# Transformer layer: gated recurrence, attention and top-2 expert routing with layer norms

A Trainium2 kernel in raw Bass, and a series of changes to it. Each change is traced through the code, then its result is given.

The kernel normalises 64 token tiles of 128 rows, runs a gated recurrence over sequences of 256 steps, then attention, then a mixture of eight experts with two picked per token. Each engine has its own instruction stream, and 16 groups of four tiles pass between engines through SBUF buffers and PSUM banks that alternate between two slots. Named semaphores order everything: the vector engine computes moments, the Pool engine takes the power of -0.5 and splits the expert weights into fp16 high and low parts, the tensor engine transposes and multiplies, and the scalar engine evacuates banks. Routed rows are scattered to `xs` in DRAM, processed in blocks of 256 rows, stored to `ys`, and gathered back into `gat` by indirect DMAs issued from the Pool queue. The vector engine then combines the two gathered rows of each token with the residual, and the sync engine stores the result.

## The inputs

The reference program's inputs, by name, type and shape:

~~~text
L0_attn_x: float32 [32, 256, 128]
L0_attn_W_hg: float32 [384, 128]
L0_attn_b_hg: float32 [384]
L0_attn_W_out: float32 [128, 192]
L0_attn_b_out: float32 [128]
L0_attn_h0: float32 [192]
L0_ffn_ln1_g: float32 [128]
L0_ffn_ln1_b: float32 [128]
L0_ffn_ln2_g: float32 [128]
L0_ffn_ln2_b: float32 [128]
L0_ffn_Wq: float32 [128, 128]
L0_ffn_Wk: float32 [128, 128]
L0_ffn_Wv: float32 [128, 128]
L0_ffn_Wo: float32 [128, 128]
L0_ffn_Wg: float32 [128, 8]
L0_ffn_W1: float32 [8, 128, 512]
L0_ffn_b1: float32 [8, 512]
L0_ffn_W2: float32 [8, 512, 128]
L0_ffn_b2: float32 [8, 128]
~~~

## The kernel

This version passes the check below. Parts that the changes do not touch are left out, as marked.

~~~python
from contextlib import ExitStack
import numpy as np
import concourse.bass as bass
from concourse import mybir
ALU = mybir.AluOpType
ACT = mybir.ActivationFunctionType
AX = mybir.AxisListType
F32 = mybir.dt.float32
F16 = mybir.dt.float16
I32 = mybir.dt.int32
U32 = mybir.dt.uint32
P = 128
D = 128
NB, SL = 32, 256
T = NB * SL
NT = T // P
NG = NT // 4
DI = 192
HC = DI // 2
H, DH = 16, 8
NE, F = 8, 512
FC = F // P
BS = 256
# ... lines 24 to 29 left out
NBLK = BLK0[-1]
HN, HBLK = TILE0[1], BLK0[1]
EPS = 1e-5
MUL = 32.0
BIG = 3.0e38
C_ID = 0
C_MASK = C_ID + P
C_TRI = C_MASK + 5
C_KEY = C_TRI + P
C_END = C_KEY + NE
# ... lines 40 to 61 left out
def layer_kernel(nc, x, w_hg, b_hg, w_out, b_out, h0, g1, be1, g2, be2, wq, wk, wv, wo, wg, w1, b1,
# ... lines 63 to 65 left out
    xs = nc.dram_tensor("expert_in", (NBLK * BS, D), F32, kind="Internal").ap()
    ys = nc.dram_tensor("expert_out", (NBLK * BS, D), F32, kind="Internal").ap()
    ctx = ExitStack()
    with ctx:
        def sb(name, shape, dt=F32):
            return ctx.enter_context(nc.sbuf_tensor(name, shape, dt))
        def sem(name):
            return ctx.enter_context(nc.semaphore(name))
        bank = [ctx.enter_context(nc.psum_tensor(f"bank{k}", [P, 512], F32)) for k in range(8)]
        cst = sb("cst", [P, C_END])
        ident = cst[:, C_ID:C_ID + P]
        mask = [cst[:, C_MASK + j:C_MASK + j + 1] for j in range(5)]
        sel = sb("sel", [P, 5, 4, P], F16)
        blkn = sb("blkn", [1, NBLK])
        ones = sb("ones", [P, P])
        X = sb("X", [P, NT, D])
        HT = sb("HT", [P, T])
        MH = HT[:, :].rearrange("p (n d) -> p n d", d=D)
        Z = sb("Z", [P, NT, D])
        zflat = Z[:, :, :].rearrange("p n d -> p (n d)")
        mom = sb("mom", [P, 4, 6])
        ssum, sdif, sm2, sq = (sb(n, [P, 4]) for n in ("ssum", "sdif", "sm2", "sq"))
        mean, var, vare, rstd, var2, r12 = ([sb(f"{n}{s}", [P, 4]) for s in range(2)] for n in
                                            ("mean", "var", "vare", "rstd", "var2", "r12"))
        nmr = [sb(f"nmr{s}", [P, 4]) for s in range(2)]
        mhalf = sb("mhalf", [P, 4])
        xh = [sb(f"xh{s}", [P, 4, D]) for s in range(2)]
        whg = sb("whg", [P, 4, HC])
        bhg = sb("bhg", [HC, 4])
        nbg = sb("nbg", [HC, 2])
        wout = sb("wout", [HC + 1, 2, D])
        h0s = sb("h0s", [HC, 2])
        h0g = sb("h0g", [HC, 2])
        h0t = sb("h0t", [HC, 2])
        aff = sb("aff", [P, 4])
        wqk = sb("wqk", [P, 2, D])
        wvo = sb("wvo", [P, 2, D])
        wgs = sb("wgs", [P, NE])
        b1s = sb("b1s", [P, NE * FC])
        b2s = sb("b2s", [P, NE, D])
        wst = [sb(f"wst{s}", [P, F]) for s in range(2)]
        w1h, w1l, w2h, w2l = (sb(n, [P, NE, F], F16) for n in ("w1h", "w1l", "w2h", "w2l"))
        KM = [sb(f"KM{s}", [P, 4, 4, SL], F16) for s in range(2)]
        VA = [sb(f"VA{s}", [P, 2, H, 32]) for s in range(2)]
        arena = sb("arena", [P, 6976])
        at = [0]
        def view(n, dt=F32):
            words = n if dt == F32 else n // 2
            v = arena[:, at[0]:at[0] + words]
            at[0] += words
            assert at[0] <= 6976
            return v if dt == F32 else v.bitcast(dt)
        def flat4(buf):
            return buf[:, :, :].rearrange("p a d -> p (a d)")
        def gate_view(k, s):
            return zflat[0:HC, (2 * k + s) * 1024:(2 * k + s + 1) * 1024].rearrange("p (u t) -> p u t", u=2)
# ... lines 122 to 129 left out
        KA = view(1024, F16).rearrange("p (g t) -> p g t", g=4)
        QA = [v.rearrange("p (g t) -> p g t", g=4) for v in (view(1024, F16), flat4(xh[0]).bitcast(F16))]
        QM = [view(1024, F16).rearrange("p (g t) -> p g t", g=4) for _ in range(2)]
        nmax = view(2 * H).rearrange("p (t h) -> p t h", t=2)
        nmt = [view(SL, F16) for _ in range(2)]
        PT = [view(512) for _ in range(4)]
        CT = view(1024).rearrange("p (g t) -> p g t", g=4)
        rden = view(2 * H).rearrange("p (t h) -> p t h", t=2)
        CN = view(2 * D).rearrange("p (t d) -> p t d", t=2)
        CNT = view(SL)
        at[0] = 0
        MT = [view(512) for _ in range(2)]
# ... lines 142 to 153 left out
        XB = [view(2 * D).rearrange("p (h d) -> p h d", h=2) for _ in range(4)]
# ... lines 155 to 158 left out
        GH = [view(FC * BS, F16) for _ in range(2)]
        GL = [view(FC * BS, F16) for _ in range(2)]
        YB = [view(2 * D).rearrange("p (h d) -> p h d", h=2) for _ in range(2)]
# ... lines 162 to 169 left out
        dve_own = sem("dve_own")
        pool_own = sem("pool_own")
        zero_ready = sem("zero_ready")
        rows_clear = sem("rows_clear")
        ones_ready = sem("ones_ready")
        row_ones = sem("row_ones")
        preset = sem("preset")
        norm1 = sem("norm1")
        rs1 = sem("rs1")
        xh1 = sem("xh1")
        tp1 = sem("tp1")
        xt_ready = sem("xt_ready")
        hg_done = sem("hg_done")
        act_gates = sem("act_gates")
        relu_done = sem("relu_done")
        g_ready = sem("g_ready")
        v_ready = sem("v_ready")
        scan_done = sem("scan_done")
        y_done = sem("y_done")
        x1_ready = sem("x1_ready")
        norm3 = sem("norm3")
        var2_ready = sem("var2_ready")
        rs3 = sem("rs3")
        xh3 = sem("xh3")
        nmr_ready = sem("nmr_ready")
        z_ready = sem("z_ready")
        tp3 = sem("tp3")
        ht_ready = sem("ht_ready")
        htb_ready = sem("htb_ready")
        qk_done = sem("qk_done")
        v_done = sem("v_done")
        hi_ready = sem("hi_ready")
        lo_ready = sem("lo_ready")
        va_ready = sem("va_ready")
        selk_done = sem("selk_done")
        ka_ready = sem("ka_ready")
        km_ready = sem("km_ready")
# ... lines 207 to 237 left out
        exp6 = sem("exp6")
        idx_ready = sem("idx_ready")
        tab_ready = sem("tab_ready")
        route_done = sem("route_done")
        scattered = [sem(f"scattered{k}") for k in range(2)]
        xb_in = [sem(f"xb_in{k}") for k in range(4)]
        tp7 = sem("tp7")
        xmh_ready = sem("xmh_ready")
        xml_ready = sem("xml_ready")
        up_done = sem("up_done")
        gelu_done = sem("gelu_done")
        gl_ready = sem("gl_ready")
        down_done = sem("down_done")
        yb_ready = sem("yb_ready")
        yb_out = [sem(f"yb_out{k}") for k in range(2)]
        gat_in = [sem(f"gat_in{k}") for k in range(NG)]
        comb = sem("comb")
        o_out = [sem(f"o_out{k}") for k in range(2)]
        den_ready = sem("den_ready")
        xm_own = sem("xm_own")
        gh_own = sem("gh_own")
        cmb_own = sem("cmb_own")
        NPAR = 18
        def flat(ap):
            return ap.rearrange("p a d -> p (a d)")
        def tile(buf, n):
            return flat(buf[:, bass.ds(n, 1), :])
        def tiles(buf, i):
            return buf[:, bass.ds(4 * i, 4), :]
        def cols(buf, i, n):
            return buf[:, bass.ds(i * n, n)]
        def used(eng, sem_, n):
            if not isinstance(n, int) or n >= 1:
                eng.wait_ge(sem_, n)
        def two_by_two(eng, n, body, lo=0):
            for i in range(2 * (lo == 0)):
                body(i, i)
            with eng.Fori(max(lo // 2, 1), n // 2) as r:
                for s in range(2):
                    body(2 * r + s, s)
        def peeled(eng, n, body):
            body(1, 1)
            body(2, 0)
            with eng.Fori(1, (n - 2) // 2) as r:
                for s in range(2):
                    body(2 * r + 1 + s, 1 - s)
        def sequences(eng, first, body):
            last = SEQ0[1 if first == 0 else 2] - 1
            body(first, 0, tail=False)
            body(first + 1, 1)
            with eng.Fori(first // 2 + 1, last // 2) as r:
                for s in range(2):
                    body(2 * r + s, s)
            body(last - 1, 0, front=False)
            body(last, 1, front=False, nxt=False)
        def skewed(eng, n, first, second, lo=0):
            first(lo, 0)
            for i in range(2 * (lo == 0)):
                first(i + 1, 1 - i)
                second(i, i)
            with eng.Fori(max(lo // 2, 1), (n - 2) // 2) as r:
                for s in range(2):
                    first(2 * r + s + 1, 1 - s)
# ... lines 301 to 316 left out
        def exists(b):
            return not isinstance(b, int) or 0 <= b < NBLK
        block = ctx.enter_context(nc.Block())
        @block.sync
        def _(sp):
            def par(dst, src):
                sp.dma_start(dst, src).then_inc(params_in, 16)
            def load_x(i, s):
                sp.dma_start(tiles(X, i), x_tok[:, bass.ds(4 * i, 4), :]).then_inc(x_in[s], 16)
            load_x(0, 0)
            sp.dma_start(cst[:, :], const).then_inc(const_in, 16)
            load_x(1, 1)
            par(sel[:, :, :, :].rearrange("p a g c -> p (a g c)"), const_sel)
            par(blkn[:, :], const_blk)
            par(whg[:, :, :], w_hg.rearrange("d (k c) -> d k c", c=HC))
            par(bhg[:, :], b_hg)
            par(wout[0:HC, :, :], w_out.rearrange("(u c) d -> c u d", c=HC))
            par(wout[HC:HC + 1, 1, :], b_out)
            par(h0s[:, :], h0)
            par(aff[:, 0:1], g1)
            par(aff[:, 1:2], be1)
            par(aff[:, 2:3], g2)
            par(aff[:, 3:4], be2)
            par(wqk[:, 0, :], wq)
            par(wqk[:, 1, :], wk)
            par(wvo[:, 0, :], wv)
            par(wvo[:, 1, :], wo)
            par(wgs[:, :], wg)
            par(b1s[:, :], b1)
            par(b2s[:, :, :], b2.rearrange("(a e) d -> a e d", a=1).broadcast_to([P, NE, D]))
            with sp.Fori(1, NG // 2) as r:
                for s in range(2):
                    sp.wait_ge(x_in[s], 16 * r)
                    load_x(2 * r + s, s)
            sp.wait_ge(zero_ready, 1)
            rows = NBLK * BS // P
            xz = xs.rearrange("(p r) d -> p (r d)", r=rows)
            for k in range(rows * D // 512):
                sp.dma_start(xz[:, 512 * k:512 * k + 512], zero).then_inc(rows_clear, 16)
            for k in range(2 * NE):
                if k >= 2:
                    sp.wait_ge(wsplit, 2 * (k - 1))
                e = k % NE
                if k < NE:
                    sp.dma_start(wst[k % 2][:, :], w1[e]).then_inc(wst_in[k % 2], 16)
                else:
                    sp.dma_start(wst[k % 2][:, :].rearrange("p (c f) -> p c f", c=FC),
                                 w2[e].rearrange("(c f) d -> f c d", f=P)).then_inc(wst_in[k % 2], 16)
            def store_block(b, s):
                sp.wait_ge(yb_ready, b + 1)
                sp.dma_start(ys[bass.ds(b * BS, BS), :].rearrange("(h p) d -> p h d", p=P), YB[s])\
                  .then_inc(yb_out[s], 16)
            blocks(sp, 0, lambda b, q: store_block(b, q % 2))
            for i in range(NG):
                sp.wait_ge(comb, i + 1)
                sp.dma_start(out_tok[:, 4 * i:4 * i + 4, :], ob[i % 2]).then_inc(o_out[i % 2], 16)
            for s in range(2):
                sp.wait_ge(o_out[s], 16 * NG // 2)
        @block.gpsimd
        def _(pool):
            nc.gpsimd.memset(zero, 0.0).then_inc(zero_ready, 1)
            nc.gpsimd.memset(mhalf[:, :], -0.5).then_inc(preset, 1)
            nc.gpsimd.memset(ones[:, :], 1.0).then_inc(ones_ready, 1)
            for s in range(2):
                nc.gpsimd.memset(VA[s][:, :, :, :], 0.0).then_inc(pool_own, 1)
            pool.wait_ge(pool_own, 2)
            for s in range(2):
                nc.gpsimd.memset(VA[s][:, :, :, DH:DH + 1], 1.0).then_inc(preset, 1)
            pool.wait_ge(preset, 3)
            def rsqrt(i, s, ready, done):
                pool.wait_ge(ready, i + 1)
                nc.gpsimd.tensor_tensor(rstd[s][:, :], vare[s][:, :], mhalf[:, :], ALU.pow).then_inc(done, 1)
            two_by_two(pool, NG, lambda i, s: rsqrt(i, s, norm1, rs1))
            def values_step(i, s):
                for u in range(2):
                    pool.wait_ge(g_ready, 2 * i + u + 1)
                    nc.gpsimd.tensor_tensor(zg[s][:, u, :], zg[s][:, u, :], hv[s][:, u, :], ALU.mult)\
                        .then_inc(v_ready, 1)
            two_by_two(pool, NG, values_step)
            def rsqrt_twice(i, s):
                used(pool, z_ready, i - 1)
                rsqrt(i, s, norm3, rs3)
                pool.wait_ge(var2_ready, i + 1)
                nc.gpsimd.tensor_tensor(r12[s][:, :], var2[s][:, :], mhalf[:, :], ALU.pow).then_inc(rs3, 1)
            two_by_two(pool, NG, rsqrt_twice)
            def slice_step(b, s):
                nc.gpsimd.tensor_copy(htb[s], cols(HT, b, SL)).then_inc(htb_ready, 1)
            pool.wait_ge(ht_ready, 1)
            pool.wait_ge(rows_clear, 16 * (NBLK * BS // 512))
            slice_step(0, 0)
            slice_step(1, 1)
            def next_slice(b, s):
                pool.wait_ge(v_done, b - 1)
                slice_step(b, s)
            for k in range(2 * NE):
                whi, wlo = (w1h, w1l) if k < NE else (w2h, w2l)
                e, src = k % NE, wst[k % 2][:, :]
                pool.wait_ge(wst_in[k % 2], 16 * (k // 2 + 1))
                nc.gpsimd.tensor_copy(whi[:, e, :], src).then_inc(wsplit, 1)
                pool.wait_ge(wsplit, 2 * k + 1)
                nc.gpsimd.tensor_tensor(wlo[:, e, :], src, whi[:, e, :], ALU.subtract).then_inc(wsplit, 1)
                if k == 4:
                    pool.wait_ge(ht_ready, 2)
                    next_slice(2, 0)
            next_slice(3, 1)
            pool.wait_ge(ht_ready, NG)
            with pool.Fori(2, SEQ0[1] // 2) as r:
                for s in range(2):
                    next_slice(2 * r + s, s)
            def norm5_step(i, s):
                rsqrt(i, s, norm5, rs5)
                nc.gpsimd.tensor_tensor(tiles(X, i), tiles(X, i), tiles(Z, i), ALU.add).then_inc(base_ready, 1)
            def scatter(n):
                for k in range(2):
                    pool.indirect_dma_start(xs, bass.IndirectOffsetOnAxis(idx[:, k, n:n + 1], 0),
                                            MH[:, n, :], None).then_inc(scattered[n // HN], 16)
            two_by_two(pool, GRP0[1], norm5_step)
            pool.wait_ge(lg_done, GRP0[1])
            next_slice(SEQ0[1], 0)
            next_slice(SEQ0[1] + 1, 1)
            pool.wait_ge(mh_ready, GRP0[1])
            pool.wait_ge(idx_ready, 1)
            for n in range(HN):
                scatter(n)
                b = SEQ0[1] + 2 + n // 4
                if n % 4 == 3 and b < NB:
                    next_slice(b, b % 2)
            two_by_two(pool, NG, norm5_step, lo=GRP0[1])
            pool.wait_ge(mh_ready, NG)
            pool.wait_ge(idx_ready, 2)
            for n in range(HN, NT):
                scatter(n)
            pool.wait_ge(base_ready, NG)
            pool.wait_ge(scattered[0], 32 * HN)
            pool.wait_ge(scattered[1], 32 * (NT - HN))
            for part in range(2):
                for s in range(2):
                    pool.wait_ge(yb_out[s], 8 * BLK0[part + 1])
                for n in range(TILE0[part], TILE0[part + 1]):
                    for k in range(2):
                        pool.indirect_dma_start(gat[k][:, n, :], None, ys[0:BS * BLK0[part + 1], :],
                                                bass.IndirectOffsetOnAxis(idx[:, k, n:n + 1], 0))\
                            .then_inc(gat_in[n // 4], 16)
        @block.scalar
        def _(act):
            def copy(dst, src):
                return nc.scalar.activation(dst, src, ACT.Copy)
            def evac1(i, s):
                act.wait_ge(tp1, i + 1)
                copy(cols(HT, i, 512), bank[6 + s][:, :]).then_inc(xt_ready, 1)
            two_by_two(act, NG, evac1)
            act.wait_ge(bias_ready, 1)
            nc.scalar.activation(h0g[:, :], h0s[:, :], ACT.Sigmoid).then_inc(act_gates, 1)
            def gates(i, s):
                used(act, scan_done, 4 * (i - 1))
                for u in range(2):
                    act.wait_ge(hg_done, 2 * i + u + 1)
                    H_, G_ = bank[2 * u][0:HC, :], bank[2 * u + 1][0:HC, :]
# ... lines 475 to 478 left out
            gates(0, 0)
            peeled(act, NG, gates)
            gates(NG - 1, 1)
            def evac3(i, s):
                act.wait_ge(nmr_ready, i + 1)
                for t in range(4):
                    last = nc.scalar.activation(tile(Z, 4 * i + t), tile(X, 4 * i + t), ACT.Identity,
                                                bias=nmr[s][:, t:t + 1], scale=rstd[s][:, t:t + 1])
                last.then_inc(z_ready, 1)
                act.wait_ge(tp3, i + 1)
                nc.scalar.activation(cols(HT, i, 512), bank[6 + s][:, :], ACT.Identity,
                                     bias=aff[:, 1:2], scale=aff[:, 0:1]).then_inc(ht_ready, 1)
            two_by_two(act, NG, evac3)
            def front_hi(n, s):
                act.wait_ge(qk_done, n + 1)
                copy(hi[s], bank[7][:, :]).then_inc(hi_ready, 1)
            def front_ka(n):
                used(act, km_ready, n)
                for half in range(2):
                    act.wait_ge(selk_done, 2 * n + half + 1)
                    nc.scalar.activation(flat(KA[:, 2 * half:2 * half + 2, :]), bank[6 + half][:, :],
                                         ACT.Identity, bias=mask[4]).then_inc(ka_ready, 1)
            def front_qa(n, s):
                for half in range(2):
                    act.wait_ge(selq_done, 2 * n + half + 1)
                    copy(flat(QA[s][:, 2 * half:2 * half + 2, :]), bank[6 + half][:, :]).then_inc(qa_ready, 1)
            def front_qm(n, s, half):
                act.wait_ge(selm_done, 2 * n + half + 1)
                copy(flat(QM[s][:, 2 * half:2 * half + 2, :]), bank[7 - half][:, :]).then_inc(qm_ready, 1)
            def exp_step(b, c):
                act.wait_ge(st_done, 16 * b + c + 1)
                used(act, pv_done, 16 * b + c - 3)
                nc.scalar.activation(PT[c % 4], bank[2 + c % 2][:, :], ACT.Exp, scale=DH ** -0.5)\
                    .then_inc(exp_done, 1)
            def ctx_evac(b, pair):
                act.wait_ge(pv_done, 16 * b + 8 * pair + 8)
                used(act, ctt_done, 2 * b)
                copy(flat(CT[:, 2 * pair:2 * pair + 2, :]), bank[4 + pair][:, :]).then_inc(ct_ready, 1)
# ... lines 517 to 533 left out
            def evac5(i, s):
                act.wait_ge(xh5, i + 1)
                copy(tiles(MH, i), xh[s][:, :, :]).then_inc(mh_ready, 1)
                act.wait_ge(tp5, i + 1)
                used(act, lg_done, i - 1)
                nc.scalar.activation(MT[s], bank[6 + s][:, :], ACT.Identity,
                                     bias=aff[:, 3:4], scale=aff[:, 2:3]).then_inc(mt_ready, 1)
# ... lines 541 to 558 left out
            def load_block(b, q):
                act.dma_start(XB[q], xs[bass.ds(b * BS, BS), :].rearrange("(h p) d -> p h d", p=P))\
                  .then_inc(xb_in[q], 16)
# ... lines 562 to 578 left out
            def experts(b, q):
                if exists(b + 3):
                    x_hi(b + 3, (q + 3) % 4)
                if exists(b + 2):
                    gelu(b + 2, q % 2)
            act.wait_ge(scattered[0], 32 * HN)
            for q in range(4):
                load_block(q, q)
            blocks(act, -3, experts, second_part=lambda: act.wait_ge(scattered[1], 32 * (NT - HN)))
        @block.vector
        def _(dve):
            V = nc.vector
            count = [0]
            for s in range(2):
                V.memset(ot[s][HC:HC + 1, :, :], 1.0).then_inc(row_ones, 1)
            def moments(i, s, buf, base, done):
                k = base + 3 * i
                for t in range(4):
                    last = V.bn_stats(mom[:, t, :], tile(buf, 4 * i + t))
                last.then_inc(dve_own, 1)
                dve.wait_ge(dve_own, k + 1)
                V.tensor_tensor(ssum[:, :], mom[:, :, 1], mom[:, :, 4], ALU.add)
                V.tensor_tensor(sdif[:, :], mom[:, :, 1], mom[:, :, 4], ALU.subtract)
                V.tensor_tensor(sm2[:, :], mom[:, :, 2], mom[:, :, 5], ALU.add).then_inc(dve_own, 1)
                dve.wait_ge(dve_own, k + 2)
                V.tensor_scalar(mean[s][:, :], ssum[:, :], 0.5, None, ALU.mult)
                V.scalar_tensor_tensor(sq[:, :], sdif[:, :], 0.25, sdif[:, :], ALU.mult, ALU.mult)
                V.tensor_scalar(sm2[:, :], sm2[:, :], 1.0 / D, None, ALU.mult).then_inc(dve_own, 1)
                dve.wait_ge(dve_own, k + 3)
                V.tensor_tensor(var[s][:, :], sm2[:, :], sq[:, :], ALU.add)
                V.scalar_tensor_tensor(vare[s][:, :], sm2[:, :], EPS, sq[:, :], ALU.add, ALU.add).then_inc(done, 1)
            def normed(i, s, buf, rs, done, dst=None, src=None):
                for t in range(4):
                    last = V.tensor_scalar(xh[s][:, t, :] if dst is None else tile(dst, 4 * i + t),
                                           tile(buf, 4 * i + t), mean[s][:, t:t + 1],
                                           (src or rstd)[s][:, t:t + 1], ALU.subtract, ALU.mult)
                if done is not None:
                    last.then_inc(done, 1)
            def moments1(i, s):
                dve.wait_ge(x_in[s], 8 * (i - s) + 16)
                moments(i, s, X, 0, norm1)
            def normed1(i, s):
                dve.wait_ge(rs1, i + 1)
                used(dve, tp1, i - 1)
                normed(i, s, X, rs1, xh1)
            skewed(dve, NG, moments1, normed1)
            dve.wait_ge(const_in, 16)
            dve.wait_ge(params_in, 16 * NPAR)
            V.tensor_scalar(nbg[:, :], bhg[:, 2:4], -1.0, None, ALU.mult)
            V.tensor_scalar(h0t[:, :], h0s[:, :], 0.0, None, ALU.max).then_inc(bias_ready, 1)
            own1 = 3 * NG
            dve.wait_ge(act_gates, 1)
            V.scalar_tensor_tensor(h0g[:, :], h0g[:, :], 0.5, h0t[:, :], ALU.min, ALU.add).then_inc(dve_own, 1)
            dve.wait_ge(dve_own, own1 + 1)
            def gates(i, s):
                for u in range(2):
                    dve.wait_ge(act_gates, 2 * i + u + 2)
                    V.tensor_scalar(hv[s][:, u, :], bank[2 * u][0:HC, :], bhg[:, u:u + 1], 0.0,
                                    ALU.add, ALU.max).then_inc(relu_done, 1)
                    dve.wait_ge(relu_done, 2 * i + u + 1)
                    V.scalar_tensor_tensor(hv[s][:, u, :], sh[s][:, u, :], 0.5, hv[s][:, u, :],
                                           ALU.min, ALU.add).then_inc(g_ready, 1)
            def scans(i, s):
                for u in range(2):
                    dve.wait_ge(v_ready, 2 * i + u + 1)
                    for b in range(2):
                        t = slice(SL * b, SL * b + SL)
                        V.tensor_tensor_scan(ot[s][0:HC, u, t], ag[s][:, u, t], zg[s][:, u, t],
                                             h0g[:, u:u + 1], ALU.mult, ALU.add).then_inc(scan_done, 1)
            def add_y(i, s):
                dve.wait_ge(y_done, i + 1)
                V.tensor_tensor(tiles(X, i), bank[4 + s][:, :].rearrange("p (n d) -> p n d", d=D),
                                tiles(X, i), ALU.add).then_inc(x1_ready, 1)
            def recurrence(i, s):
                gates(i, s)
                add_y(i - 1, 1 - s)
                scans(i, s)
            gates(0, 0)
            scans(0, 0)
            peeled(dve, NG, recurrence)
            recurrence(NG - 1, 1)
            add_y(NG - 1, 1)
            def moments3(i, s):
                dve.wait_ge(x1_ready, i + 1)
                moments(i, s, X, own1 + 1, norm3)
                dve.wait_ge(norm3, i + 1)
                V.tensor_scalar(var2[s][:, :], var[s][:, :], 1.0 + EPS, EPS * EPS, ALU.mult, ALU.add)\
                    .then_inc(var2_ready, 1)
            def normed3(i, s):
                dve.wait_ge(rs3, 2 * i + 2)
                used(dve, tp3, i - 1)
                used(dve, z_ready, i - 1)
                V.scalar_tensor_tensor(nmr[s][:, :], mean[s][:, :], -1.0, rstd[s][:, :],
                                       ALU.mult, ALU.mult).then_inc(nmr_ready, 1)
                normed(i, s, X, rs3, xh3, src=r12)
            skewed(dve, NG, moments3, normed3)
            own3 = own1 + 1 + 3 * NG
            def front_lo(n, s):
                dve.wait_ge(hi_ready, n + 1)
                V.scalar_tensor_tensor(lo[s], hi[s], -1.0, bank[7][:, :], ALU.mult, ALU.add)\
                    .then_inc(lo_ready, 1)
            def front_v(n, s):
                dve.wait_ge(v_done, n + 1)
                used(dve, pv_done, 16 * (n - 1))
                V.tensor_copy(VA[s][:, :, :, 0:DH],
                              bank[6][:, 0:2 * D].rearrange("p (k h d) -> p k h d", k=2, d=DH))\
                    .then_inc(va_ready, 1)
            def front_mask(n, s):
                dve.wait_ge(ka_ready, 2 * n + 2)
                used(dve, st_done, 16 * (n - 1))
                for j in range(4):
                    last = V.tensor_scalar(KM[s][:, :, j, :], KA, mask[j], None, ALU.mult)
                last.then_inc(km_ready, 1)
            def max_chunk(n, c):
# ... lines 693 to 697 left out
                if c in (11, 15):
                    half, k = c // 15, H // 2 * (1 + c // 15)
                    dve.wait_ge(nmt_done, 2 * n + half + 1)
                    V.tensor_scalar(nmt[half][0:k, :], bank[6][0:k, 0:SL], 1.0 / MUL, None, ALU.mult)\
                        .then_inc(nmt_ready, 1)
            def tail_norm(m):
                for qt in range(2):
# ... lines 705 to 708 left out
                    V.tensor_tensor(CN[:, qt, :].rearrange("p (h d) -> p h d", d=DH), src[:, :, 0:DH],
                                    rden[:, qt, :, None].broadcast_to([P, H, DH]), ALU.mult)\
                        .then_inc(cn_ready, 1)
            def tail_copy(m):
                dve.wait_ge(cnt_done, m + 1)
                V.tensor_copy(CNT, bank[6][:, 0:SL]).then_inc(cnt_ready, 1)
            def tail_out(m):
                dve.wait_ge(wo_done, m + 1)
                z2 = Z[:, bass.ds(2 * m, 2), :]
                V.tensor_tensor(z2, bank[7][:, 0:2 * D].rearrange("p (n d) -> p n d", d=D), z2, ALU.add)\
                    .then_inc(x3_ready, 1)
            def attention(b, s, front=True, nxt=True, tail=True):
# ... lines 721 to 723 left out
                    max_chunk(n, 0)
                    max_chunk(n, 1)
                if tail:
                    tail_norm(b - 1)
                for c in range(2, 16):
                    if nxt:
                        max_chunk(n, c)
                    if tail and c == 3:
                        tail_copy(b - 1)
                    if tail and c == 4:
                        tail_out(b - 1)
                    if nxt and c == 4:
                        front_v(n, 1 - s)
                    if front and c == 6:
                        front_lo(b + 2, s)
            dve.wait_ge(preset, 3)
            dve.wait_ge(ht_ready, NG)
            def moments5(i, s):
                dve.wait_ge(x3_ready, 2 * i + 2)
                moments(i, s, Z, base5, norm5)
            def normed5(i, s):
                dve.wait_ge(rs5, i + 1)
                used(dve, tp5, i - 1)
                used(dve, mh_ready, i - 1)
                normed(i, s, Z, rs5, xh5)
            k = [own3]
            def step(ins):
                ins.then_inc(dve_own, 1)
                k[0] += 1
                dve.wait_ge(dve_own, k[0])
            def by_tile(v):
                return v.rearrange("p (n e) -> p n e", e=NE)
            def by_expert(v):
                return v.rearrange("p (e n) -> p e n", e=NE)
            def route(part):
# ... lines 759 to 763 left out
                def over_e(v):
                    return v[:, :, None].broadcast_to([P, nt, NE])
                keys = cst[:, None, C_KEY:C_KEY + NE].broadcast_to([P, nt, NE])
                dve.wait_ge(lg_done, GRP0[part + 1])
                dve.wait_ge(ones_ready, 1)
                step(V.tensor_copy(lg, bank[0][:, NE * TILE0[part]:NE * TILE0[part + 1]]))
                for src, oh, m, r in ((lg, oh1, m1, r1), (l2, oh2, m2, r2)):
                    step(V.tensor_reduce(m, by_tile(src), AX.X, ALU.max))
                    step(V.tensor_tensor(by_tile(key), by_tile(src), over_e(m), ALU.is_equal))
                    step(V.tensor_tensor(by_tile(key), by_tile(key), keys, ALU.mult))
                    step(V.tensor_reduce(r, by_tile(key), AX.X, ALU.max))
                    step(V.tensor_tensor(by_tile(oh), by_tile(key), over_e(r), ALU.is_equal))
                    if src is lg:
                        step(V.scalar_tensor_tensor(l2, oh1, -BIG, lg, ALU.mult, ALU.add))
                V.tensor_tensor(dif, m2, m1, ALU.subtract).then_inc(dif_ready, 1)
                step(V.tensor_tensor(by_expert(ohs).rearrange("p e n -> p n e"), by_tile(oh1), by_tile(oh2), ALU.add))
                V.tensor_reduce(tot, by_expert(ohs), AX.X, ALU.add).then_inc(tot_ready, 1)
                step(V.tensor_tensor_scan(cum, ones[:, 0:1].broadcast_to([P, NE * nt]), ohs, 0.0, ALU.mult, ALU.add))
                step(V.tensor_tensor(cum, cum, ohs, ALU.subtract))
                dve.wait_ge(cnt_sum, part + 1)
# ... lines 784 to 802 left out
                step(V.reciprocal(wts[:, 0, of_tiles], w_1))
                V.tensor_tensor(wts[:, 1, of_tiles], w_2, wts[:, 0, of_tiles], ALU.mult).then_inc(route_done, 1)
                for done in (idx_ready, tab_ready, route_done):
                    dve.wait_ge(done, part + 1)
            for part in range(2):
                first, last = SEQ0[part], SEQ0[part + 1] - 1
# ... lines 809 to 819 left out
                tail_out(last)
                base5 = k[0] - 3 * GRP0[part]
                skewed(dve, GRP0[part + 1], moments5, normed5, lo=GRP0[part])
                k[0] += 3 * (GRP0[part + 1] - GRP0[part])
                route(part)
            def x_lo(b, s):
                dve.wait_ge(xmh_ready, b + 1)
                used(dve, xml_ready, b)
                V.tensor_scalar(xm, bank[s][:, 0:BS], aff[:, 2:3], aff[:, 3:4], ALU.mult, ALU.add)\
                    .then_inc(xm_own, 1)
                dve.wait_ge(xm_own, b + 1)
                V.tensor_tensor(xml[s], xm, xmh[s], ALU.subtract).then_inc(xml_ready, 1)
            def split(b, s):
                dve.wait_ge(gelu_done, b + 1)
                used(dve, down_done, b - 1)
                V.tensor_copy(GH[s], G32[s]).then_inc(gh_own, 1)
                dve.wait_ge(gh_own, b + 1)
                V.tensor_tensor(GL[s], G32[s], GH[s], ALU.subtract).then_inc(gl_ready, 1)
            def y_out(b, s):
                e = dve.value_load(blke[0:1, bass.ds(b, 1)], min_val=0, max_val=NE - 1)
                dve.wait_ge(down_done, b + 1)
                used(dve, yb_out[s], 8 * (b - s))
                V.tensor_tensor(YB[s], bank[6 + s][:, 0:2 * D].rearrange("p (h d) -> p h d", d=D),
                                b2s[:, bass.ds(e, 1), :].broadcast_to([P, 2, D]), ALU.add).then_inc(yb_ready, 1)
            def experts(b, q):
                if exists(b + 3):
                    x_lo(b + 3, (q + 1) % 2)
                if exists(b + 1):
                    split(b + 1, (q + 1) % 2)
                if exists(b - 1):
                    y_out(b - 1, (q + 1) % 2)
            blocks(dve, -3, experts)
            y_out(NBLK - 1, 1)
            dve.wait_ge(base_ready, NG)
            for i in range(NG):
                dve.wait_ge(gat_in[i], 32 * 4)
                used(dve, comb, i)
                for t in range(4):
                    n = 4 * i + t
                    last = V.scalar_tensor_tensor(cmb[:, t, :], gat[0][:, n, :], wts[:, 0, n:n + 1],
                                                  X[:, n, :], ALU.mult, ALU.add)
                last.then_inc(cmb_own, 1)
                if i >= 2:
                    dve.wait_ge(o_out[i % 2], 16 * (i // 2))
                dve.wait_ge(cmb_own, i + 1)
                for t in range(4):
                    n = 4 * i + t
                    last = V.scalar_tensor_tensor(ob[i % 2][:, t, :], gat[1][:, n, :], wts[:, 1, n:n + 1],
                                                  cmb[:, t, :], ALU.mult, ALU.add)
                last.then_inc(comb, 1)
        @block.tensor
        def _(pe):
            def mm(dst, lhsT, rhs, start=True, stop=True):
                return nc.tensor.matmul(dst, lhsT, rhs, start=start, stop=stop)
            def transposes(bk, src, done):
                for t in range(4):
                    last = nc.tensor.transpose(bk[:, P * t:P * t + P], src[:, t, :], ident)
                last.then_inc(done, 1)
            pe.wait_ge(const_in, 16)
            def tp1_step(i, s):
                pe.wait_ge(xh1, i + 1)
                used(pe, xt_ready, i - 1)
                transposes(bank[6 + s], xh[s], tp1)
            two_by_two(pe, NG, tp1_step)
            pe.wait_ge(params_in, 16 * NPAR)
            pe.wait_ge(row_ones, 2)
            def hidden_gate(i, s):
                pe.wait_ge(xt_ready, i + 1)
                for u in range(2):
                    used(pe, act_gates, 2 * i + u)
                    used(pe, relu_done, 2 * i + u - 1)
                    mm(bank[2 * u][0:HC, :], whg[:, u, :], cols(HT, i, 512))
                    mm(bank[2 * u + 1][0:HC, :], whg[:, 2 + u, :], cols(HT, i, 512)).then_inc(hg_done, 1)
# ... lines 893 to 902 left out
            def tp3_step(i, s):
                pe.wait_ge(xh3, i + 1)
                used(pe, ht_ready, i - 1)
                transposes(bank[6 + s], xh[s], tp3)
            two_by_two(pe, NG, tp3_step)
            def banks_free(n):
                if n == 0:
                    pe.wait_ge(ht_ready, NG)
                elif n == SEQ0[1]:
                    pe.wait_ge(route_done, 1)
                else:
                    pe.wait_ge(qm_ready, 2 * n)
            def proj_qk(n, s, tail=False):
                pe.wait_ge(htb_ready, n + 1)
                if tail:
                    pe.wait_ge(x3_ready, n - 2)
                mm(bank[7][:, 0:SL], wqk[:, 0, :], htb[s])
                mm(bank[7][:, SL:2 * SL], wqk[:, 1, :], htb[s]).then_inc(qk_done, 1)
            def proj_v(n, s, tail=False, second=False):
# ... lines 922 to 925 left out
                for kt in range(2):
                    last = mm(bank[6][:, P * kt:P * kt + P], htb[s][:, P * kt:P * kt + P], wvo[:, 0, :])
                last.then_inc(v_done, 1)
            def rows(n, parts, bk, half, done):
                for gi in range(2):
                    g = 2 * half + gi
                    for k, (sl, src) in enumerate(parts):
                        last = mm(bk[:, SL * gi:SL * gi + SL], sel[:, sl, g, :], src,
                                  start=k == 0, stop=k == len(parts) - 1)
                last.then_inc(done, 1)
            q_, k_ = slice(0, SL), slice(SL, 2 * SL)
            def sel_k(n, s):
                pe.wait_ge(lo_ready, n + 1)
                used(pe, va_ready, n)
                for half in range(2):
                    rows(n, ((0, hi[s][:, k_]), (1, lo[s][:, k_])), bank[6 + half], half, selk_done)
            def sel_q(n, s):
                for half in range(2):
                    pe.wait_ge(ka_ready, 2 * n + half + 1)
                    rows(n, ((2, hi[s][:, q_]), (3, lo[s][:, q_])), bank[6 + half], half, selq_done)
# ... lines 946 to 1002 left out
            def ctx_n(m):
                pe.wait_ge(cn_ready, 2 * m + 2)
                for qt in range(2):
                    last = nc.tensor.transpose(bank[6][:, P * qt:P * qt + P], CN[:, qt, :], ident)
                last.then_inc(cnt_done, 1)
            def ctx_o(m):
                pe.wait_ge(cnt_ready, m + 1)
                for qt in range(2):
                    last = mm(bank[7][:, P * qt:P * qt + P], CNT[:, P * qt:P * qt + P], wvo[:, 1, :])
                last.then_inc(wo_done, 1)
# ... lines 1013 to 1051 left out
            def tp5_step(i, s):
                pe.wait_ge(xh5, i + 1)
                used(pe, mt_ready, i - 1)
                transposes(bank[6 + s], xh[s], tp5)
            def logits(i, s):
                pe.wait_ge(mt_ready, i + 1)
                for t in range(4):
                    last = mm(cols(bank[0], 4 * i + t, NE), MT[s][:, P * t:P * t + P], wgs[:, :])
                last.then_inc(lg_done, 1)
# ... lines 1061 to 1090 left out
            def block_t(b, q):
                pe.wait_ge(xb_in[q], 4 * (b - q) + 16)
                used(pe, xml_ready, b - 1)
                for h in range(2):
                    last = nc.tensor.transpose(bank[q % 2][:, P * h:P * h + P], XB[q][:, h, :], ident)
                last.then_inc(tp7, 1)
            def expert_of(b):
                return pe.value_load(blke[0:1, bass.ds(b, 1)], min_val=0, max_val=NE - 1)
            def part(w, e, c):
                return w[:, bass.ds(e, 1), P * c:P * c + P].rearrange("p a f -> p (a f)")
# ... lines 1101 to 1122 left out
            def experts(b, q):
                if exists(b + 3):
                    block_t(b + 3, (q + 3) % 4)
                if exists(b + 2):
                    up(b + 2, q % 2)
                if exists(b):
                    down(b, q % 2)
            blocks(pe, -3, experts)
def kernel(**inputs):
# ... lines 1132 to 1161 left out
    args = [nc.dram_tensor(k, v.shape, mybir.dt.from_np(v.dtype), kind="ExternalInput").ap()
            for k, v in arrays.items()]
    args.append(nc.dram_tensor("out", (NB, SL, D), F32, kind="ExternalOutput").ap())
# ... lines 1165 to 1167 left out
~~~

## The check

Each version is built for the chip and then run in the instruction-level simulator with its race detector on. The run must end, and the outputs must be finite and agree with the reference within bounds. A version can fail by a data race (a PSUM bank conflict among them), a semaphore race, a deadlock, NaN or inf, wrong values, a read of memory that it has not written, or a refusal by the build. The simulator fills memory that was never written with NaN and refuses most reads of bytes that still belong to an earlier tile.

## Change 1, to the kernel above

~~~diff
--- before.py
+++ after.py
@@ -453,10 +453,11 @@
                 for s in range(2):
                     pool.wait_ge(yb_out[s], 8 * BLK0[part + 1])
                 for n in range(TILE0[part], TILE0[part + 1]):
+                    done = gat_in[1 + (n - HN) // 4 if part else 0]
                     for k in range(2):
                         pool.indirect_dma_start(gat[k][:, n, :], None, ys[0:BS * BLK0[part + 1], :],
                                                 bass.IndirectOffsetOnAxis(idx[:, k, n:n + 1], 0))\
-                            .then_inc(gat_in[n // 4], 16)
+                            .then_inc(done, 16)
         @block.scalar
         def _(act):
             def copy(dst, src):
~~~

The gather DMAs of the first part now all increment `gat_in[0]`, and those of the second part increment `gat_in[1 + (n - HN) // 4]`. Two things are to be checked: whether each `gat_in[i]` that the vector engine waits on at `32 * 4` reaches that count, and whether that count on `gat_in[i]` means that the four tiles of `gat` read next have landed.

`scatter` indexes two semaphores by `n // HN` up to tile 63, so `HN` is at least 32. The first part sends two gathers per tile to `gat_in[0]`, at least 64 DMAs and a final count of `32 * HN`, 1024 or more. The second part holds at most 32 tiles, so its indices run from 1 to 8 at most. The combine still waits on `gat_in[i]` up to i = 15; from 9 on nothing in this loop raises the count, and those waits stay unmet. They come later in program order than the wait for i = 0.

At i = 0 the vector engine waits for `gat_in[0]` at 128 and then reads tiles 0 to 3. Pool issues the first part's gathers with no wait between them. The Trainium skill ("DMA: Bandwidth & Descriptors") states that sixteen engines each post +1 and that DMAs in flight on one semaphore can fill each other's count. Increments of later tiles can therefore make up 128 while rows of tiles 0 to 3 are missing. The wait does not name the gathers it needs.

Verdict: it fails with a semaphore race.

Result: the version failed with a semaphore race.

~~~text
SemaphoreRace: DVE (I-6475) waits for semaphore $194 gat_in0 >= 128, which can be met by Pool (I-995) (incremented it to 16), Pool (I-998) (incremented it to 32), Pool (I-1001) (incremented it to 48), Pool (I-1004) (incremented it to 64), Pool (I-1007) (incremented it to 80), Pool (I-1010) (incremented it to 96), Pool (I-1013) (incremented it to 112), Pool (I-1016) (incremented it to 128) and also by Pool (I-1253) (incremented it to 1392), Pool (I-1256) (incremented it to 1408), Pool (I-1259) (incremented it to 1424), Pool (I-1262) (incremented it to 1440), Pool (I-1265) (incremented it to 1456), Pool (I-1268) (incremented it to 1472), Pool (I-1271) (incremented it to 1488), Pool (I-1274) (incremented it to 1504): on hardware the wait may pass after either.
~~~

## Change 2, to the kernel above

~~~diff
--- before.py
+++ after.py
@@ -88,6 +88,7 @@
         mean, var, vare, rstd, var2, r12 = ([sb(f"{n}{s}", [P, 4]) for s in range(2)] for n in
                                             ("mean", "var", "vare", "rstd", "var2", "r12"))
         nmr = [sb(f"nmr{s}", [P, 4]) for s in range(2)]
+        epsc = sb("epsc", [P, 4])
         mhalf = sb("mhalf", [P, 4])
         xh = [sb(f"xh{s}", [P, 4, D]) for s in range(2)]
         whg = sb("whg", [P, 4, HC])
@@ -188,7 +189,6 @@
         y_done = sem("y_done")
         x1_ready = sem("x1_ready")
         norm3 = sem("norm3")
-        var2_ready = sem("var2_ready")
         rs3 = sem("rs3")
         xh3 = sem("xh3")
         nmr_ready = sem("nmr_ready")
@@ -250,7 +250,7 @@
         down_done = sem("down_done")
         yb_ready = sem("yb_ready")
         yb_out = [sem(f"yb_out{k}") for k in range(2)]
-        gat_in = [sem(f"gat_in{k}") for k in range(NG)]
+        gat_in = [sem(f"gat_in{k}") for k in range(1 + GRP0[2] - GRP0[1])]
         comb = sem("comb")
         o_out = [sem(f"o_out{k}") for k in range(2)]
         den_ready = sem("den_ready")
@@ -376,6 +376,7 @@
         def _(pool):
             nc.gpsimd.memset(zero, 0.0).then_inc(zero_ready, 1)
             nc.gpsimd.memset(mhalf[:, :], -0.5).then_inc(preset, 1)
+            nc.gpsimd.memset(epsc[:, :], EPS).then_inc(preset, 1)
             nc.gpsimd.memset(ones[:, :], 1.0).then_inc(ones_ready, 1)
             for s in range(2):
                 nc.gpsimd.memset(VA[s][:, :, :, :], 0.0).then_inc(pool_own, 1)
@@ -395,9 +396,18 @@
             two_by_two(pool, NG, values_step)
             def rsqrt_twice(i, s):
                 used(pool, z_ready, i - 1)
-                rsqrt(i, s, norm3, rs3)
-                pool.wait_ge(var2_ready, i + 1)
-                nc.gpsimd.tensor_tensor(r12[s][:, :], var2[s][:, :], mhalf[:, :], ALU.pow).then_inc(rs3, 1)
+                rsqrt(i, s, norm3, pool_own)
+                k = 5 * i + 2
+                pool.wait_ge(pool_own, k + 1)
+                nc.gpsimd.tensor_tensor(var2[s][:, :], var[s][:, :], rstd[s][:, :], ALU.mult).then_inc(pool_own, 1)
+                pool.wait_ge(pool_own, k + 2)
+                nc.gpsimd.tensor_tensor(var2[s][:, :], var2[s][:, :], rstd[s][:, :], ALU.mult).then_inc(pool_own, 1)
+                pool.wait_ge(pool_own, k + 3)
+                nc.gpsimd.tensor_tensor(var2[s][:, :], var2[s][:, :], epsc[:, :], ALU.add).then_inc(pool_own, 1)
+                pool.wait_ge(pool_own, k + 4)
+                nc.gpsimd.tensor_tensor(r12[s][:, :], var2[s][:, :], mhalf[:, :], ALU.pow).then_inc(pool_own, 1)
+                pool.wait_ge(pool_own, k + 5)
+                nc.gpsimd.tensor_tensor(r12[s][:, :], r12[s][:, :], rstd[s][:, :], ALU.mult).then_inc(rs3, 1)
             two_by_two(pool, NG, rsqrt_twice)
             def slice_step(b, s):
                 nc.gpsimd.tensor_copy(htb[s], cols(HT, b, SL)).then_inc(htb_ready, 1)
@@ -405,9 +415,6 @@
             pool.wait_ge(rows_clear, 16 * (NBLK * BS // 512))
             slice_step(0, 0)
             slice_step(1, 1)
-            def next_slice(b, s):
-                pool.wait_ge(v_done, b - 1)
-                slice_step(b, s)
             for k in range(2 * NE):
                 whi, wlo = (w1h, w1l) if k < NE else (w2h, w2l)
                 e, src = k % NE, wst[k % 2][:, :]
@@ -415,12 +422,11 @@
                 nc.gpsimd.tensor_copy(whi[:, e, :], src).then_inc(wsplit, 1)
                 pool.wait_ge(wsplit, 2 * k + 1)
                 nc.gpsimd.tensor_tensor(wlo[:, e, :], src, whi[:, e, :], ALU.subtract).then_inc(wsplit, 1)
-                if k == 4:
-                    pool.wait_ge(ht_ready, 2)
-                    next_slice(2, 0)
-            next_slice(3, 1)
             pool.wait_ge(ht_ready, NG)
-            with pool.Fori(2, SEQ0[1] // 2) as r:
+            def next_slice(b, s):
+                pool.wait_ge(v_done, b - 1)
+                slice_step(b, s)
+            with pool.Fori(1, SEQ0[1] // 2) as r:
                 for s in range(2):
                     next_slice(2 * r + s, s)
             def norm5_step(i, s):
@@ -453,10 +459,11 @@
                 for s in range(2):
                     pool.wait_ge(yb_out[s], 8 * BLK0[part + 1])
                 for n in range(TILE0[part], TILE0[part + 1]):
+                    done = gat_in[1 + (n - HN) // 4 if part else 0]
                     for k in range(2):
                         pool.indirect_dma_start(gat[k][:, n, :], None, ys[0:BS * BLK0[part + 1], :],
                                                 bass.IndirectOffsetOnAxis(idx[:, k, n:n + 1], 0))\
-                            .then_inc(gat_in[n // 4], 16)
+                            .then_inc(done, 16)
         @block.scalar
         def _(act):
             def copy(dst, src):
@@ -661,11 +668,8 @@
             def moments3(i, s):
                 dve.wait_ge(x1_ready, i + 1)
                 moments(i, s, X, own1 + 1, norm3)
-                dve.wait_ge(norm3, i + 1)
-                V.tensor_scalar(var2[s][:, :], var[s][:, :], 1.0 + EPS, EPS * EPS, ALU.mult, ALU.add)\
-                    .then_inc(var2_ready, 1)
             def normed3(i, s):
-                dve.wait_ge(rs3, 2 * i + 2)
+                dve.wait_ge(rs3, i + 1)
                 used(dve, tp3, i - 1)
                 used(dve, z_ready, i - 1)
                 V.scalar_tensor_tensor(nmr[s][:, :], mean[s][:, :], -1.0, rstd[s][:, :],
@@ -736,7 +740,7 @@
                         front_v(n, 1 - s)
                     if front and c == 6:
                         front_lo(b + 2, s)
-            dve.wait_ge(preset, 3)
+            dve.wait_ge(preset, 4)
             dve.wait_ge(ht_ready, NG)
             def moments5(i, s):
                 dve.wait_ge(x3_ready, 2 * i + 2)
@@ -852,7 +856,10 @@
             y_out(NBLK - 1, 1)
             dve.wait_ge(base_ready, NG)
             for i in range(NG):
-                dve.wait_ge(gat_in[i], 32 * 4)
+                if i < GRP0[1]:
+                    dve.wait_ge(gat_in[0], 32 * HN)
+                else:
+                    dve.wait_ge(gat_in[1 + i - GRP0[1]], 32 * 4)
                 used(dve, comb, i)
                 for t in range(4):
                     n = 4 * i + t
~~~

The Pool engine now derives `r12` in steps counted by `pool_own`, using a new `epsc`; gathers share fewer `gat_in` semaphores, and slices 2 and 3 of `htb` come later. Two things are to be checked: whether the counts of `pool_own` in `rsqrt_twice` order each step after the one it reads, and whether `pool.wait_ge(preset, 3)` covers the memsets of `mhalf` and `epsc`.

The two zero memsets of `VA` leave `pool_own` at 2, and `k = 5 * i + 2` is 2 for i = 0. `rsqrt` raises it to k + 1; the two multiplies, the add of `epsc` and the pow raise it to k + 2 through k + 5. Each following step waits for exactly that count. The last multiply adds to `rs3` instead, so five increments per trip match the next k, and `normed3` asks for one `rs3` per group.

`mhalf` and `epsc` are set before the zero memsets of `VA`, which `pool.wait_ge(pool_own, 2)` waits for. The Trainium skill states that each Q7 core is strict FIFO ("TensorE: Matmul & The Clock Gate") and that completion needs all eight cores ("GPSIMD Engine Reference"). So both have completed by then, and 3 covers them. The four memsets meet the vector engine's 4.

`gat_in[0]` is awaited at its whole total, `32 * HN`; each second-part semaphore gets eight gathers, 128. `Fori(1, SEQ0[1] // 2)` resumes `htb` at slice 2, in order.

Verdict: it passes the check.

Result: the version passed the check.

## Change 3, on top of change 2

~~~diff
--- before.py
+++ after.py
@@ -383,7 +383,7 @@
             pool.wait_ge(pool_own, 2)
             for s in range(2):
                 nc.gpsimd.memset(VA[s][:, :, :, DH:DH + 1], 1.0).then_inc(preset, 1)
-            pool.wait_ge(preset, 3)
+            pool.wait_ge(preset, 4)
             def rsqrt(i, s, ready, done):
                 pool.wait_ge(ready, i + 1)
                 nc.gpsimd.tensor_tensor(rstd[s][:, :], vare[s][:, :], mhalf[:, :], ALU.pow).then_inc(done, 1)
~~~

The Pool engine's wait on `preset`, ahead of `rsqrt`, is raised from 3 to 4. Two things are to be checked: whether the memsets issued ahead of that wait increment `preset` four times and include those of `mhalf` and `epsc`, and whether the `pool_own` waits in `rsqrt_twice` start from the count that the memsets of `VA` leave.

Ahead of the wait the Pool queue issues the memset of `mhalf`, the memset of `epsc`, and for s = 0 and 1 the memset of `VA[s][:, :, :, DH:DH + 1]`; each ends in `.then_inc(preset, 1)`. The memset of `ones` counts on `ones_ready` and the zero memsets of `VA` on `pool_own`. The sum on `preset` is 1 + 1 + 2 = 4. The last two need only `pool_own` at 2, which the zero memsets just before them supply, so no other engine is involved. The wait is met, and at the full 4 both `mhalf` and `epsc` have been written before any Pool step reads them.

The zero memsets add one each, so `pool_own` stands at 2. The first phase's `rsqrt` counts on `rs1` and leaves it there. In `rsqrt_twice`, `k` is 2 for i = 0, and the waits ask for 3, 4, 5, 6 and 7 after five single increments. For i = 1, `k` is 7, the value just reached; sixteen trips end at 82. Every wait follows the step it names.

Verdict: it passes the check.

Result: the version passed the check.

## Change 4, to the kernel above

~~~diff
--- before.py
+++ after.py
@@ -382,7 +382,7 @@
             pool.wait_ge(pool_own, 2)
             for s in range(2):
                 nc.gpsimd.memset(VA[s][:, :, :, DH:DH + 1], 1.0).then_inc(preset, 1)
-            pool.wait_ge(preset, 3)
+            pool.wait_ge(preset, 4)
             def rsqrt(i, s, ready, done):
                 pool.wait_ge(ready, i + 1)
                 nc.gpsimd.tensor_tensor(rstd[s][:, :], vare[s][:, :], mhalf[:, :], ALU.pow).then_inc(done, 1)
~~~

The Pool engine's wait on `preset`, ahead of `rsqrt`, is raised from 3 to 4. Two things are to be checked: whether the memset of `mhalf` has completed before `rsqrt` reads it, and whether the increments of `preset` that can arrive before this wait add up to 4.

The memset of `mhalf` is the first instruction on the Pool queue that adds to `preset`, and `rsqrt` stands behind the wait. The write thus precedes the read in any run that gets past the wait.

The other two increments ahead of the wait come from the memsets of `VA[s][:, :, :, DH:DH + 1]` for s = 0 and 1. The memset of `ones` counts on `ones_ready` and the zero memsets on `pool_own`. The sum is 3, and the wait asks for 4.

Pool parks there, so `rs1` stays 0. The vector engine runs `moments1` for groups 0 and 1 and parks in `normed1(0)` on `rs1` at 1, so `xh1` stays 0. The tensor engine passes `const_in` and parks on `xh1` at 1, so `tp1` stays 0, and the scalar engine parks in `evac1` on `tp1` at 1. The sync engine loads weights 0 and 1 and parks on `wsplit` at 2, which Pool's split would supply. None of these engines adds to `preset` before its parked wait, so the circle is closed.

Verdict: it deadlocks.

Result: the version deadlocked.

~~~text
DeadlockException: Deadlock detected!
simulate(): machine quiescent with 35 timeline(s) still parked — deadlock:
  core 0 I-1382: parked on SemWait { wait: SyncWait { sync_type: semaphore, id: 115, ant_name: Some("tp1"), wait_mode: sem_ge_imm, wait_value: Some(1), wait_reg: None }, receive_overhead_ns: 8 }
  core 0 I-1384: parked on DeviceAcquire { device: Engine { engine: Activation, component: WAIT_STAGE }, role: OTHER, parts: DeviceParts { mask: 65535, mode: 0 } }
  core 0 I-1386: parked on DeviceAcquire { device: Engine { engine: Activation, component: WAIT_STAGE }, role: OTHER, parts: DeviceParts { mask: 65535, mode: 0 } }
  core 0 I-158: parked on SemWait { wait: SyncWait { sync_type: semaphore, id: 162, ant_name: Some("wsplit"), wait_mode: sem_ge_imm, wait_value: Some(2), wait_reg: None }, receive_overhead_ns: 0 }
[cut]
~~~

## Change 5, to the kernel above

~~~diff
--- before.py
+++ after.py
@@ -415,12 +415,11 @@
                 nc.gpsimd.tensor_copy(whi[:, e, :], src).then_inc(wsplit, 1)
                 pool.wait_ge(wsplit, 2 * k + 1)
                 nc.gpsimd.tensor_tensor(wlo[:, e, :], src, whi[:, e, :], ALU.subtract).then_inc(wsplit, 1)
-                if k == 4:
-                    pool.wait_ge(ht_ready, 2)
-                    next_slice(2, 0)
-            next_slice(3, 1)
             pool.wait_ge(ht_ready, NG)
-            with pool.Fori(2, SEQ0[1] // 2) as r:
+            def next_slice(b, s):
+                pool.wait_ge(v_done, b - 1)
+                slice_step(b, s)
+            with pool.Fori(1, SEQ0[1] // 2) as r:
                 for s in range(2):
                     next_slice(2 * r + s, s)
             def norm5_step(i, s):
~~~

The Pool engine no longer copies slices 2 and 3 of `htb` during and just after the weight split; its loop now copies them after the wait for `ht_ready` at `NG`. Two things are to be checked: whether `Fori(1, SEQ0[1] // 2)` writes every slice once and in the order that `htb_ready` counts, and whether `ht_ready` can reach `NG` without slices 2 and 3.

`slice_step(0, 0)` and `slice_step(1, 1)` write slices 0 and 1. The loop variable r starts at 1, and the slice is `2 * r + s`, so the loop writes 2, 3, 4 and on to `SEQ0[1] - 1`; the calls for `SEQ0[1]` and `SEQ0[1] + 1` follow. Each slice adds one to `htb_ready`, in rising order, so count n + 1 means slice n, as `proj_qk` expects. Each copy from slice 2 on waits for `v_done` at `b - 1`: 1 for slice 2 and 2 for slice 3, the projections of slices 0 and 1 in the same slots. `next_slice` is defined before its first call.

`ht_ready` is raised by `evac3` on the scalar engine, which waits for `nmr_ready` and `tp3`. Those come from `normed3` and `tp3_step`, fed by `rs3` and `xh3`. Pool issues all sixteen trips of `rsqrt_twice` before the weight split, and the split waits only on `wst_in` and on its own `wsplit`. None of these steps reads `htb`, so `ht_ready` reaches 16 with only slices 0 and 1 copied, and Pool goes on.

Verdict: it passes the check.

Result: the version passed the check.
